# A change to a kernel

A Trainium2 kernel in Tile for eight cores. Each change is traced through the code before it is run; then its result is given, and at the end why.

## The inputs

From the reference program:

~~~python
kernel_name = 'mk_xattn_ffn_d1_seqx_r2_5c1a54'
~~~

The reference program's inputs, by name, type and shape, before any split over the cores:

~~~text
x: bfloat16 [2, 1024, 2048]
ctx_4096: bfloat16 [2, 2048, 2048]
L0_xattn_x1_scale: bfloat16 [1]
L0_xattn_x1_zp: bfloat16 [1]
L0_xattn_x2_scale: bfloat16 [1]
L0_xattn_x2_zp: bfloat16 [1]
L0_ffn_w_gate: bfloat16 [1024, 2048]
L0_ffn_s_wgate: bfloat16 [1024]
L0_ffn_w_up: bfloat16 [1024, 2048]
L0_ffn_s_wup: bfloat16 [1024]
L0_ffn_w_down: bfloat16 [2048, 1024]
L0_ffn_s_wdown: bfloat16 [2048]
L0_ffn_inv_gate: bfloat16 [2048]
L0_ffn_inv_up: bfloat16 [2048]
L0_ffn_inv_inter: bfloat16 [1024]
~~~

## The kernel

This version passes the check below.

~~~python
import concourse.bass as bass
import concourse.tile as tile
from concourse import mybir
from concourse.libnrt import (
    PhysicalAddress,
    get_dma_mask_from_physical,
    logical_to_physical_core_id,
)
from concourse.masks import make_identity
F32 = mybir.dt.float32
F16 = mybir.dt.float16
BF16 = mybir.dt.bfloat16
I16 = mybir.dt.int16
ALU = mybir.AluOpType
ACTF = mybir.ActivationFunctionType
GROUPS = [list(range(8))]
EPS = 1e-5
BIG = 1536.0
NT = 10
def input_shard_spec():
    eight = ("core_a", "core_b", "hbm")
    return {
        "x": ("core_a", ("core_b", "hbm"), None),
        "ctx_4096": ("core_a", None, None),
        "L0_ffn_w_gate": (eight, None),
        "L0_ffn_w_up": (eight, None),
        "L0_ffn_w_down": (eight, None),
    }
def kernel(tc, ins, outs):
    nc = tc.nc
    V, A, T, G = nc.vector, nc.scalar, nc.tensor, nc.gpsimd
    out = outs[0]
    x_d = ins["x"].rearrange("b s d -> (b s) d")
    ctx_d = ins["ctx_4096"].rearrange("b s d -> (b s) d")
    wg_d, wu_d, wd_d = ins["L0_ffn_w_gate"], ins["L0_ffn_w_up"], ins["L0_ffn_w_down"]
    out_v = out.rearrange("b s d -> (b s) d").rearrange("(r t p) c -> t p r c", r=8, t=2)
    P = tc.sbuf_pool(name="persist", bufs=1)
    TP = tc.psum_pool(name="tp", bufs=2)
    ACC = tc.psum_pool(name="acc", bufs=6)
    S4 = tc.sbuf_pool(name="s4", bufs=6)
    SM = tc.sbuf_pool(name="small", bufs=4)
    QT = tc.sbuf_pool(name="qt", bufs=4)
    WGU = tc.sbuf_pool(name="wgu", bufs=1)
    with tc.manual_schedule(), P as P, TP as TP, ACC as ACC, S4 as S4, SM as SM, QT as QT, WGU as WGU:
        bc = {}
        def row(t, n):
            w = t.shape[-1]
            G.memset(t[:, :].bitcast(F32), 0.0)
            nc.sync.dma_start(out=t[0:128:32, :], in_=ins["L0_ffn_" + n][:].unsqueeze(0).to_broadcast([4, w]))
        def spread(t):
            v = t[:, :].bitcast(F32)
            V.stream_shuffle(v, v, [0] * 32)
        x2 = [P.tile([128, 2048], F32, name=f"x2_{t}") for t in range(2)]
        x_t = [x2[t][:, 1024:2048].bitcast(BF16) for t in range(2)]
        for h in range(2):
            nc.sync.dma_start(out=x_t[0][:, h * 1024:(h + 1) * 1024], in_=x_d[0:128, h * 1024:(h + 1) * 1024])
        raw = P.tile([128, 4], BF16, name="rawsc")
        for i, n in enumerate(("x1_scale", "x2_scale", "x1_zp", "x2_zp")):
            nc.sync.dma_start(out=raw[:, i:i + 1], in_=ins["L0_xattn_" + n][:].unsqueeze(0).to_broadcast([128, 1]))
        nc.sync.dma_start(out=x_t[1], in_=x_d[128:256, :])
        rx0 = P.tile([128, 8192], BF16, name="rx0")
        rx1 = P.tile([128, 8192], BF16, name="rx1")
        ab = {}
        for i, n in enumerate(("inv_gate", "inv_up")):
            bc[n] = rx1[:, i * 2048:(i + 1) * 2048]
            ab[n] = rx1[:, (2 + i) * 2048:(3 + i) * 2048]
        id16 = P.tile([128, 128], F16, name="id16")
        idb = P.tile([128, 128], BF16, name="idb")
        make_identity(nc, idb[:])
        make_identity(nc, id16[:])
        half = P.tile([128, 1], F32, name="half")
        G.memset(half[:], -0.5)
        big = P.tile([128, 2], F32, name="big")
        G.memset(big[:, 0:1], BIG)
        G.memset(big[:, 1:2], -BIG)
        ones = P.tile([128, 1], F16, name="ones")
        G.memset(ones[:], 1.0)
        sc4 = P.tile([128, 4], F32, name="sc4")
        rs = P.tile([128, 2], F32, name="rs")
        nz1 = P.tile([128, 1], F32, name="nz1")
        s12 = P.tile([128, 1], F32, name="s12")
        nsz = P.tile([128, 1], F32, name="nsz")
        rs1, rs2 = rs[:, 0:1], rs[:, 1:2]
        z1, z2 = sc4[:, 2:3], sc4[:, 3:4]
        wps = TP.tile([128, 4, 128], F32, name="wps", tag="tps")
        for i in range(66):
            T.matmul(wps[:, 0, :], id16[:], id16[:], start=True, stop=True)
        rx0v = [rx0[:, i * 1024:(i + 1) * 1024] for i in range(8)]
        sh_g = [v.rearrange("p (k i) -> p k i", k=8) for v in rx0v[0:2]]
        sh_u = [v.rearrange("p (k i) -> p k i", k=8) for v in rx0v[2:4]]
        sh_d = [v.rearrange("p (a b c) -> p a b c", a=4, b=2) for v in rx0v[4:6]]
        rd = rx0v[6:8]
        def power(ve):
            r = SM.tile([128, 1], F32, name="rstd", tag="rstd")
            G.tensor_tensor(r[:], ve[:], half[:], ALU.pow)
            return r
        def stats_begin():
            return SM.tile([128, 4, 6], F32, name="st", tag="st")
        def stats_chunk(st, src, c):
            V.bn_stats(st[:, c, :], src[:, c * 512:(c + 1) * 512])
        def stats_end(st):
            mv = SM.tile([128, 2], F32, name="mv", tag="mv")
            V.bn_aggr(mv[:], st[:].rearrange("p a b -> p (a b)"))
            ve = SM.tile([128, 1], F32, name="ve", tag="ve")
            V.tensor_scalar(ve[:], mv[:, 1:2], EPS, None, ALU.add)
            return mv, power(ve)
        def transpose8(q, h, ident, dt):
            ps = TP.tile([128, 8, 128], dt, name="tps", tag="tps")
            for j in range(8):
                k = h * 8 + j
                T.transpose(ps[:, j, :], q[:, k * 128:(k + 1) * 128], ident[:])
            return ps
        x1T = [QT.tile([128, 16, 128], F16, name=f"x1T{t}", tag="qt") for t in range(2)]
        q1 = [S4.tile([128, 2048], F16, name=f"q1_{t}", tag="s4") for t in range(2)]
        def share(cc, sem, dst, src):
            return cc.remote_dma_broadcast_einops(dst, src, remote_sem=sem, repeat="R p c -> S p R c")
        def hs(h):
            return slice(h * 1024, (h + 1) * 1024)
        st = stats_begin()
        for c in range(4):
            stats_chunk(st, x_t[0], c)
        mv, rstd = stats_end(st)
        V.tensor_copy(sc4[:], raw[:])
        V.reciprocal(rs[:], sc4[:, 0:2])
        V.tensor_scalar(nz1[:], sc4[:, 2:3], -1.0, None, ALU.mult)
        V.tensor_tensor(s12[:], sc4[:, 0:1], sc4[:, 1:2], ALU.mult)
        V.scalar_tensor_tensor(nsz[:], s12[:], -1.0, sc4[:, 3:4], ALU.mult, ALU.mult)
        a0 = SM.tile([128, 1], F32, name="a", tag="a")
        b0 = SM.tile([128, 1], F32, name="b", tag="b")
        V.tensor_tensor(a0[:], rstd[:], rs1, ALU.mult)
        V.scalar_tensor_tensor(b0[:], mv[:, 0:1], a0[:, 0:1], z1, ALU.mult, ALU.subtract)
        def q1_p1(h, e=V):
            e.tensor_scalar(q1[0][:, hs(h)].bitcast(I16), x_t[0][:, hs(h)], a0[:, 0:1], b0[:, 0:1],
                            ALU.mult, ALU.subtract)
        def q1_p2(t, sl, e=V):
            e.tensor_scalar(q1[t][:, sl], q1[t][:, sl].bitcast(I16), 0.0, 255.0, ALU.max, ALU.min)
        sm1 = SM.tile([128, 2], F32, name="sm1", tag="sm1")
        nm1 = SM.tile([128, 1], F32, name="nm1", tag="nm1")
        ve1 = SM.tile([128, 1], F32, name="ve", tag="ve")
        A.activation(q1[1][:], x_t[1], ACTF.Identity, accum_out=sm1[:, 0:1])
        A.activation(nm1[:], sm1[:, 0:1], ACTF.Copy, scale=-1.0 / 2048)
        A.activation(q1[1][:], x_t[1], ACTF.Square, bias=nm1[:, 0:1], accum_out=sm1[:, 1:2])
        gW = [WGU.tile([128, 8, 8, 128], BF16, name=f"gw{p}") for p in range(2)]
        uW = [WGU.tile([128, 8, 8, 128], BF16, name=f"uw{p}") for p in range(2)]
        WS = (("g", "inv_gate"), ("u", "inv_up"))
        def ln2_head(t, st, meanwhile=None):
            mv, rstd = stats_end(st)
            if meanwhile:
                meanwhile()
            nb = SM.tile([128, 1], F32, name="nb", tag="b")
            V.scalar_tensor_tensor(nb[:], mv[:, 0:1], -1.0, rstd[:], ALU.mult, ALU.mult)
            xn = S4.tile([128, 2048], BF16, name="xn", tag="s4")
            an = S4.tile([128, 2048], BF16, name="an", tag="s4")
            A.activation(xn[:, hs(1)], x2[t][:, hs(1)], ACTF.Identity, scale=rstd[:, 0:1], bias=nb[:, 0:1])
            V.tensor_scalar(xn[:, hs(0)], x2[t][:, hs(0)], rstd[:, 0:1], nb[:, 0:1], ALU.mult, ALU.add)
            for h in range(2):
                V.tensor_scalar(an[:, hs(h)].bitcast(I16), xn[:, hs(h)].bitcast(I16), 0x7FFF, None, ALU.bitwise_and)
            return xn, an
        def ln2_scale(an, w, inv):
            q = S4.tile([128, 2048], F16, name="q2" + w, tag="s4")
            mx = SM.tile([128, 1], F32, name="mx", tag="mx")
            V.tensor_tensor_reduce(q[:].bitcast(BF16), an[:], ab[inv], 1.0, 0.0, ALU.mult, ALU.max, mx[:])
            sc = SM.tile([128, 1], F32, name="sc", tag="sc" + w)
            rq = SM.tile([128, 1], F32, name="rq", tag="rq")
            V.tensor_scalar(sc[:], mx[:], 1.0 / 127.0, 1e-8, ALU.mult, ALU.max)
            V.reciprocal(rq[:], sc[:])
            return q, sc, rq
        def ln2_q(xn, inv, q, rq, e1=G):
            for h in range(2):
                xs = S4.tile([128, 1024], F32, name="xs", tag="s4")
                (G, e1)[h].tensor_tensor(xs[:], xn[:, hs(h)], bc[inv][:, hs(h)], ALU.mult)
                A.activation(q[:, hs(h)].bitcast(I16), xs[:], ACTF.Copy, scale=rq[:, 0:1])
        def ln2_products(xn, inv, xs=None):
            xs = xs or [S4.tile([128, 1024], F32, name="xs", tag="s4")[:] for _ in range(2)]
            for h in range(2):
                G.tensor_tensor(xs[h], xn[:, hs(h)], bc[inv][:, hs(h)], ALU.mult)
            return xs
        def ln2_q_split(xs, q, rq):
            lo, hi = slice(0, 512), slice(512, 1024)
            A.activation(q[:, lo].bitcast(I16), xs[0][:, lo], ACTF.Copy, scale=rq[:, 0:1])
            V.tensor_scalar(q[:, hi].bitcast(I16), xs[0][:, hi], rq[:, 0:1], None, ALU.mult)
            A.activation(q[:, hs(1)].bitcast(I16), xs[1], ACTF.Copy, scale=rq[:, 0:1])
        def ln2_p2(q, hh=(0, 1)):
            for h in hh:
                V.tensor_copy(q[:, hs(h)], q[:, hs(h)].bitcast(I16))
        def ln2_t(q, qt, hh=(0, 1)):
            for h in hh:
                ps = transpose8(q, h, id16, F16)
                if h == 0:
                    V.tensor_copy(qt[:, 0:8, :], ps[:])
                else:
                    A.copy(qt[:, 8:16, :], ps[:])
        def new_qt(name):
            return QT.tile([128, 16, 128], F16, name=name, tag="qt")
        def mm_w(accs, qt, W, k, js):
            for j in js:
                T.matmul(accs[j][:], qt[:, k, :], W[k // 8][:, 4 * j:4 * j + 4, k % 8, :],
                         start=k == 0, stop=k == 15)
        def new_acc(n):
            return [ACC.tile([128, 512], F32, name="acc", tag="acc") for _ in range(n)]
        CP = tc.sbuf_pool(name="ctxp", bufs=1)
        with CP as CP:
            ctxA, ctxB = [None] * 16, [None] * 16
            def load(k, h):
                if h == 0 and k in (10, 12):
                    pair = S4.tile([128, 2048], F16, name="ctxP", tag="s4")
                    ctxA[k], ctxA[k + 1] = pair[:, 0:1024], pair[:, 1024:2048]
                if h == 0:
                    if not 10 <= k <= 13:
                        ctxA[k] = CP.tile([128, 1024], F16, name="ctxA", tag="ctxA", bufs=10)
                    ct = ctxA[k]
                else:
                    ct = CP.tile([128, 1024], F16, name=f"ctxB{k}")
                    ctxB[k] = ct
                nc.sync.dma_start(out=ct[:].bitcast(BF16), in_=ctx_d[k * 128:(k + 1) * 128, hs(h)])
            def p1(k, h, on_act):
                ct = (ctxA if h == 0 else ctxB)[k]
                r, i = ct[:].bitcast(BF16), ct[:].bitcast(I16)
                if on_act:
                    A.activation(i, r, ACTF.Identity, scale=rs2, bias=z2)
                else:
                    V.tensor_scalar(i, r, rs2, z2, ALU.mult, ALU.add)
            def p2(k, h):
                ct = (ctxA if h == 0 else ctxB)[k]
                V.tensor_scalar(ct[:], ct[:].bitcast(I16), 255.0, 0.0, ALU.min, ALU.max)
            def quant(k, h, on_act):
                p1(k, h, on_act)
                p2(k, h)
            acc0 = [ACC.tile([128, 512], F32, name="acc", tag="acc") for _ in range(4)]
            acc1 = [ACC.tile([128, 512], F32, name="acc", tag="acc") for _ in range(2)]
            def xmm(t, k, cs):
                acc = (acc0, acc1)[t]
                for c in cs:
                    src = ctxA[k] if c < 2 else ctxB[k]
                    T.matmul(acc[c][:], x1T[t][:, k, :], src[:, (c % 2) * 512:(c % 2 + 1) * 512],
                             start=k == 0, stop=k == (15 if t or c > 1 else 14))
            for k in range(2):
                load(k, 0)
                load(k, 1)
            q1_p1(0)
            q1_p1(1, G)
            q1_p2(0, hs(0))
            p1(0, 0, False)
            p2(0, 0)
            ps = transpose8(q1[0], 0, id16, F16)
            V.tensor_scalar(x1T[0][:, 0:8, :], ps[:], z1, None, ALU.subtract)
            p1(0, 1, False)
            p2(0, 1)
            def aabs(n):
                V.tensor_scalar(ab[n].bitcast(I16), bc[n].bitcast(I16), 0x7FFF, None, ALU.bitwise_and)
            on_act_b = (10, 12, 14, 15)
            def loads(k):
                if k < NT:
                    load(k, 0)
                    load(k, 1)
                elif k == NT:
                    for kk in range(NT, 16):
                        load(kk, 0)
            t1_next = 0
            def t1_mm(n):
                nonlocal t1_next
                for _ in range(n):
                    xmm(1, t1_next, range(2))
                    t1_next += 1
            def quant_slab(k, acts):
                for h in range(2):
                    p1(k, h, h in acts)
                for h in (1, 0):
                    p2(k, h)
            def keep_warm(n):
                for _ in range(n):
                    T.matmul(acc1[0][:, 0:128], id16[:], id16[:], start=True, stop=True)
            loads(2)
            loads(3)
            keep_warm(14)
            xmm(0, 0, range(4))
            keep_warm(14)
            p1(1, 0, False)
            V.tensor_scalar(ve1[:], sm1[:, 1:2], 1.0 / 2048, EPS, ALU.mult, ALU.add)
            r1 = power(ve1)
            q1_p2(0, hs(1), G)
            p1(1, 1, True)
            p2(1, 0)
            a1 = SM.tile([128, 1], F32, name="a", tag="a")
            b1 = SM.tile([128, 1], F32, name="b", tag="b")
            p2(1, 1)
            xmm(0, 1, range(4))
            loads(4)
            V.tensor_tensor(a1[:], r1[:], rs1, ALU.mult)
            V.scalar_tensor_tensor(b1[:], nm1[:], a1[:, 0:1], z1, ALU.mult, ALU.add)
            def q1_1(h):
                A.activation(q1[1][:, hs(h)].bitcast(I16), x_t[1][:, hs(h)], ACTF.Identity,
                             scale=a1[:, 0:1], bias=b1[:, 0:1])
            q1_1(0)
            p1(2, 0, False)
            p1(2, 1, False)
            p2(2, 0)
            p2(2, 1)
            xmm(0, 2, range(4))
            loads(5)
            p1(3, 0, True)
            q1_1(1)
            p1(3, 1, False)
            q1_p2(1, hs(0))
            tx = transpose8(q1[1], 0, id16, F16)
            p2(3, 1)
            p2(3, 0)
            V.tensor_scalar(x1T[1][:, 0:8, :], tx[:], z1, None, ALU.subtract)
            xmm(0, 3, range(4))
            t1_mm(3)
            loads(6)
            quant_slab(4, (0,))
            q1_p2(1, hs(1))
            xmm(0, 4, range(4))
            tx = transpose8(q1[1], 1, id16, F16)
            t1_mm(1)
            loads(7)
            quant_slab(5, (0,))
            xmm(0, 5, range(4))
            ps = transpose8(q1[0], 1, id16, F16)
            t1_mm(1)
            for k in range(6, NT):
                loads(k + 2)
                quant_slab(k, (0,))
                if k == 6:
                    A.activation(x1T[1][:, 8:16, :], tx[:], ACTF.Identity, bias=nz1[:, 0:1])
                if k == 7:
                    A.activation(x1T[0][:, 8:16, :], ps[:], ACTF.Identity, bias=nz1[:, 0:1])
                xmm(0, k, range(4))
                t1_mm(1)
            for k in range(NT, 16, 2):
                load(k, 1)
                load(k + 1, 1)
                p1(k, 0, True)
                p1(k + 1, 0, False)
                p2(k + 1, 0)
                p2(k, 0)
                xmm(0, k + 1, (0, 1))
                xmm(0, k, (0, 1))
                t1_mm(1)
            for src, at in ((wg_d, 0), (wu_d, 2048)):
                nc.sync.dma_start_transpose(out=rx0[:, at:at + 2048].rearrange("p (k i) -> p k i", k=16), in_=src[:, :])
            nc.sync.dma_start(out=bc["inv_gate"], in_=ins["L0_ffn_inv_gate"][:].unsqueeze(0).to_broadcast([128, 2048]))
            for i in range(2):
                nc.sync.dma_start(out=rd[i], in_=wd_d[i * 128:(i + 1) * 128, :])
            row(bc["inv_up"], "inv_up")
            def evac_x2(t, c, acc):
                sl = slice(c * 512, (c + 1) * 512)
                V.scalar_tensor_tensor(x2[t][:, sl], acc[:], s12[:, 0:1], x_t[t][:, sl], ALU.mult, ALU.add)
            st0 = stats_begin()
            for k in range(NT, 16):
                quant(k, 1, k in on_act_b)
                if k in (13, 14):
                    evac_x2(0, k - 13, acc0[k - 13])
                if k == 15:
                    stats_chunk(st0, x2[0], 0)
                    stats_chunk(st0, x2[0], 1)
                xmm(0, k, (2,))
                for kk in {13: (10, 11), 14: (12,), 15: (13, 14, 15)}.get(k, ()):
                    xmm(0, kk, (3,))
            COL = tc.collective(replica_groups=GROUPS, alternate_barrier_sems=True,
                                shared_outs=[w[:] for w in gW + uW], sems=8)
            cc = COL.__enter__()
            def share_w(i, w, sh):
                ks = slice(i % 2 * 4, i % 2 * 4 + 4)
                dst = w[:, :, ks, :]
                inc = share(cc, cc.sems[i], dst.rearrange("p r k i -> p r (k i)"),
                            sh[:, ks, :].rearrange("p k i -> p (k i)"))
                return i, inc, dst
            incs = [share_w(i, gW[i // 2], sh_g[i // 2]) for i in range(4)]
            def down_shard():
                for p in range(2):
                    ps = TP.tile([128, 4, 2, 128], BF16, name="tps", tag="tps")
                    for j in range(4):
                        for i in range(2):
                            T.transpose(ps[:, j, i, :], rd[i][:, (p * 4 + j) * 128:(p * 4 + j + 1) * 128], idb[:])
                    A.copy(sh_d[p], ps[:])
            beta = []
            def betas():
                for t in range(2):
                    pr = TP.tile([128, 1], F32, name="pr", tag="tps")
                    for k in range(16):
                        T.matmul(pr[:], x1T[t][:, k, :], ones[:], start=k == 0, stop=k == 15)
                    bt = P.tile([128, 1], F32, name=f"beta{t}")
                    A.activation(bt[:], pr[:], ACTF.Copy, scale=nsz[:, 0:1])
                    beta.append(bt)
            def evac_t1(*cs):
                for c in cs:
                    evac_x2(1, c, acc1[c])
                    stats_chunk(st1, x2[1], c)
            t1_mm(16 - t1_next)
            for c in (2, 3):
                evac_x2(0, c, acc0[c])
                stats_chunk(st0, x2[0], c)
                acc1.append(ACC.tile([128, 512], F32, name="acc", tag="acc"))
            xn0, an0 = ln2_head(0, st0, lambda: aabs("inv_gate"))
            for k in range(16):
                xmm(1, k, (2,))
            qg0, sg0, rqg0 = ln2_scale(an0, "g", "inv_gate")
            ln2_q_split(ln2_products(xn0, "inv_gate"), qg0, rqg0)
            ln2_p2(qg0, (0,))
            st1 = stats_begin()
            for k in range(12):
                xmm(1, k, (3,))
            evac_x2(1, 0, acc1[0])
            ln2_p2(qg0, (1,))
            tg0 = new_qt("tg0")
            ln2_t(qg0, tg0, (0,))
            for k in range(12, 16):
                xmm(1, k, (3,))
        DN = tc.sbuf_pool(name="dn", bufs=1)
        S2 = tc.sbuf_pool(name="s2p", bufs=4)
        with DN as DN, S2 as S2:
            dW = [DN.tile([128, 8, 1024], BF16, name=f"dn{p}") for p in range(2)]
            for n, w in (("s_wgate", 1024), ("s_wup", 1024), ("inv_inter", 1024), ("s_wdown", 2048)):
                bc[n] = DN.tile([128, w], BF16, name="bc_" + n)
            def bc_load(*names):
                for n in names:
                    w = bc[n].shape[-1]
                    nc.sync.dma_start(out=bc[n][:], in_=ins["L0_ffn_" + n][:].unsqueeze(0).to_broadcast([128, w]))
            def js_(j):
                return slice(j * 512, (j + 1) * 512)
            def inter_g(acc, sc):
                r = []
                for j in range(2):
                    g = S2.tile([128, 512], F32, name="g", tag="s2")
                    V.scalar_tensor_tensor(g[:], acc[j][:], sc[:, 0:1], bc["s_wgate"][:, js_(j)], ALU.mult, ALU.mult)
                    A.activation(g[:], g[:], ACTF.Silu)
                    r.append(g)
                return r
            def inter_pre(gs, sc):
                for j in range(2):
                    V.scalar_tensor_tensor(gs[j][:], gs[j][:], sc[:, 0:1], bc["s_wup"][:, js_(j)], ALU.mult, ALU.mult)
            def inter_begin():
                it = S4.tile([128, 1024], F32, name="it", tag="s4")
                mx = SM.tile([128, 4], F32, name="mx2", tag="mx2")
                return it, mx, [], {}
            def inter_u(state, accs, gs, *pieces):
                it, mx, done, us = state
                ps = []
                for acc, (lo, hi) in zip(accs, pieces):
                    j, a, b = lo // 512, lo % 512, (hi - 1) % 512 + 1
                    if j not in us:
                        us[j] = S2.tile([128, 512], F32, name="u", tag="s2")
                    u = us[j]
                    src = acc[:, 0:hi - lo]
                    V.tensor_tensor(u[:, a:b], src, gs[j][:, a:b], ALU.mult)
                    ps.append((lo, hi, u[:, a:b], it[:, lo:hi].bitcast(BF16)[:, 0:hi - lo]))
                for lo, hi, u, ib in ps:
                    V.tensor_scalar(ib, u, 10.0, -10.0, ALU.min, ALU.max)
                for lo, hi, u, ib in ps:
                    V.tensor_tensor(u, ib, bc["inv_inter"][:, lo:hi], ALU.mult)
                for lo, hi, u, ib in ps:
                    V.tensor_reduce(mx[:, len(done):len(done) + 1], u, mybir.AxisListType.X, ALU.max,
                                    apply_absolute_value=True)
                    done.append(lo)
            def inter_scale(state):
                it, mx, done, us = state
                sc = SM.tile([128, 1], F32, name="sci", tag="sci")
                rq = SM.tile([128, 1], F32, name="rq", tag="rq")
                V.tensor_reduce(sc[:], mx[:, 0:len(done)], mybir.AxisListType.X, ALU.max)
                V.tensor_scalar(sc[:], sc[:], 1.0 / 127.0, 1e-8, ALU.mult, ALU.max)
                V.reciprocal(rq[:], sc[:])
                qq = QT.tile([128, 16, 128], F16, name="qi", tag="qt")
                return sc, rq, qq, qq[:, 8:16, :].rearrange("p a b -> p (a b)")
            def inter_q(state, q, rq):
                us = state[3]
                V.tensor_scalar(q[:, js_(0)], us[0][:], rq[:, 0:1], BIG, ALU.mult, ALU.add)
                A.activation(q[:, js_(1)], us[1][:], ACTF.Identity, scale=rq[:, 0:1], bias=big[:, 0:1])
            def inter_t(q, qt, between=None):
                ps = []
                for h in range(2):
                    ps.append(TP.tile([128, 4, 128], F16, name="tps", tag="tps"))
                    for j in range(4):
                        T.transpose(ps[h][:, j, :], q[:, (h * 4 + j) * 128:(h * 4 + j + 1) * 128], id16[:])
                if between:
                    between()
                V.tensor_scalar(qt[:, 0:4, :], ps[0][:], BIG, None, ALU.subtract)
                A.activation(qt[:, 4:8, :], ps[1][:], ACTF.Identity, bias=big[:, 1:2])
            bc_load("s_wgate", "s_wup", "inv_inter")
            row(bc["s_wdown"], "s_wdown")
            incs += [share_w(4 + i, uW[i // 2], sh_u[i // 2]) for i in range(4)]
            ln2_t(qg0, tg0, (1,))
            stats_chunk(st1, x2[1], 0)
            for i, inc, dst in incs:
                cc.wait_inc(cc.sems[i], inc, acquire=[dst])
            spread(bc["inv_up"])
            A.activation(ab["inv_up"], bc["inv_up"], ACTF.Abs)
            acc = new_acc(2)
            for k in range(4):
                mm_w(acc, tg0, gW, k, (0, 1))
            down_shard()
            for k in range(4, 8):
                mm_w(acc, tg0, gW, k, (0, 1))
            betas()
            evac_t1(1)
            qu0, su0, rqu0 = ln2_scale(an0, "u", "inv_up")
            ln2_q(xn0, "inv_up", qu0, rqu0)
            for c in (2, 3):
                evac_x2(1, c, acc1[c])
                if c == 2:
                    stats_chunk(st1, x2[1], c)
                ln2_p2(qu0, (c - 2,))
            for k in range(8, 12):
                mm_w(acc, tg0, gW, k, (0, 1))
            tu0 = new_qt("tu0")
            ln2_t(qu0, tu0, (0,))
            for k in range(12, 14):
                mm_w(acc, tg0, gW, k, (0, 1))
            ln2_t(qu0, tu0, (1,))
            stats_chunk(st1, x2[1], 3)
            xn1, an1 = ln2_head(1, st1)
            for k in range(14, 16):
                mm_w(acc, tg0, gW, k, (0, 1))
            A.activation(half[:], half[:], ACTF.Silu)
            qg1, sg1, rqg1 = ln2_scale(an1, "g", "inv_gate")
            ln2_q_split(ln2_products(xn1, "inv_gate"), qg1, rqg1)
            accg = acc
            acc = new_acc(2)
            for k in range(12):
                mm_w(acc, tu0, uW, k, (0, 1))
            COL.__exit__(None, None, None)
            COL2 = tc.collective(replica_groups=GROUPS, alternate_barrier_sems=True,
                                 shared_outs=[d[:] for d in dW], sems=2)
            with COL2 as cc:
                incs = [share(cc, cc.sems[p], dW[p][:], sh_d[p].rearrange("p a b c -> p (a b c)"))
                        for p in range(2)]
                for p in range(2):
                    cc.wait_inc(cc.sems[p], incs[p], acquire=[dW[p][:]])
            xsu = ln2_products(xn1, "inv_up", [bc["inv_gate"].bitcast(F32), ab["inv_gate"].bitcast(F32)])
            xb = P.tile([128, 256], F32, name="xb")
            G.tensor_scalar(xb[:], x2[0][:, 1536:1792], beta[0][:, 0:1], None, ALU.add)
            ln2_p2(qg1, (0,))
            ln2_p2(qg1, (1,))
            tg1 = new_qt("tg1")
            ln2_t(qg1, tg1, (0,))
            for j in range(2):
                for k in range(12, 16):
                    mm_w(acc, tu0, uW, k, (j,))
                if j == 0:
                    ln2_t(qg1, tg1, (1,))
            gs0 = inter_g(accg, sg0)
            spread(bc["s_wdown"][:, hs(0)])
            inter_pre(gs0, su0)
            i0 = inter_begin()
            inter_u(i0, acc, gs0, (0, 512), (512, 1024))
            si0, rq0, ti0, q0 = inter_scale(i0)
            inter_q(i0, q0, rq0)
            spread(bc["s_wdown"][:, hs(1)])
            accg = new_acc(2)
            for j in range(2):
                for k in range(16):
                    mm_w(accg, tg1, gW, k, (j,))
                    if (j, k) == (1, 12):
                        inter_t(q0, ti0)
            qu1, su1, rqu1 = ln2_scale(an1, "u", "inv_up")
            for h in range(2):
                A.activation(qu1[:, hs(h)].bitcast(I16), xsu[h], ACTF.Copy, scale=rqu1[:, 0:1])
            tu1 = new_qt("tu1")
            def slots(w, n):
                return w.rearrange("p (r c) -> p r c", c=n)
            PARTS = [[], []]
            for t, widths in ((0, (512, 512, 256, 256, 256, 256)), (1, (256,) * 8)):
                bufs = ([w[:].rearrange("p a k c -> p (a k c)") for w in gW], [rx0[:], rx1[:]])[t]
                at = 0
                for w in widths:
                    b = bufs[at // 1024][:, at % 1024 * 8:(at % 1024 + w) * 8]
                    PARTS[t].append((slice(at, at + w), slots(b, w)))
                    at += w
            ob = [S4.tile([128, 2048], BF16, name=f"ob{t}", tag="s4") for t in range(2)]
            def down(t, i, qt, sc, cc, e=V):
                tmp = down_mm(t, i, qt, sc)
                down_send(t, i, tmp, cc, e)
            def down_on_pool(t, i, qt, sc, cc):
                sl, r = PARTS[t][i]
                tmp = S2.tile([128, 512], F32, name="otmp", tag="s2")
                o = tmp[:, 0:sl.stop - sl.start]
                a = down_acc(t, i, qt)
                A.activation(o, a[:, 0:sl.stop - sl.start], ACTF.Copy, scale=sc[:, 0:1])
                G.tensor_tensor(o, o, bc["s_wdown"][:, sl], ALU.mult)
                G.tensor_tensor(ob[t][:, sl], o, xb[:], ALU.add)
                send(t, i, cc)
            def down_acc(t, i, qt):
                sl, r = PARTS[t][i]
                n = sl.stop - sl.start
                a = new_acc(1)[0]
                for k in range(8):
                    v = dW[k // 4][:].rearrange("p r (k h) -> p r k h", k=4)
                    c0 = sl.start // 256
                    T.matmul(a[:, 0:n], qt[:, k, :], v[:, c0:c0 + n // 256, k % 4, :], start=k == 0, stop=k == 7)
                return a
            def down_mm(t, i, qt, sc, evac=True):
                sl, r = PARTS[t][i]
                n = sl.stop - sl.start
                a = down_acc(t, i, qt)
                tmp = S2.tile([128, 512], F32, name="otmp", tag="s2")
                def ev():
                    V.scalar_tensor_tensor(tmp[:, 0:n], a[:, 0:n], sc[:, 0:1], bc["s_wdown"][:, sl], ALU.mult, ALU.mult)
                if evac:
                    ev()
                    return tmp
                return tmp, ev
            def down_send(t, i, tmp, cc, e=V):
                sl, r = PARTS[t][i]
                n = sl.stop - sl.start
                e.scalar_tensor_tensor(ob[t][:, sl], tmp[:, 0:n], beta[t][:, 0:1], x2[t][:, sl], ALU.add, ALU.add)
                send(t, i, cc)
            def send(t, i, cc):
                sl, r = PARTS[t][i]
                sem, local = cc.sems[len(PARTS[0]) * t + i], cc.sems[-1]
                last = t == 1 and i == len(PARTS[1]) - 1
                for arm in tc.SwitchCoreId([mybir.EngineType.Pool, mybir.EngineType.SP]):
                    rank = arm.logical % 8
                    base = arm.logical - rank
                    dst = logical_to_physical_core_id(base, arm.node_id_4, trn_type="TRN2")
                    if rank:
                        pa = PhysicalAddress.from_phys(dst)
                        mask = get_dma_mask_from_physical(arm.pa.phys, dst)
                        cc.remote_dma_fused([bass.RemoteDMATransfer(
                            dma_engine_mask=mask,
                            srcs=[ob[t][:, sl]],
                            dsts=[bass.Dst(r[:, rank, :], rid=pa.rid, pnc=pa.pnc, write_sem=sem.sem)])],
                            local_sem=local)
                        if last:
                            cc.wait_inc(local, sum(map(len, PARTS)) * bin(mask).count("1"), acquire_for_writing=[o[:] for o in ob],
                                        block_collective=True)
                    else:
                        if not t and not i:
                            cc.wait_entry_barrier(synchronizes=[p[1] for ps in PARTS for p in ps])
                        n = 0
                        for q in range(1, 8):
                            src = logical_to_physical_core_id(base + q, arm.node_id_4, trn_type="TRN2")
                            n += bin(get_dma_mask_from_physical(src, dst)).count("1")
                        nc.sync.dma_start(out=out_v[t, :, 0, sl], in_=ob[t][:, sl])
                        cc.wait_inc(sem, n, acquire=[r])
                        nc.sync.dma_start(out=out_v[t, :, 1:, sl], in_=r[:, 1:, :])
            with tc.collective(replica_groups=GROUPS, alternate_barrier_sems=True,
                               shared_outs=[w[:] for w in gW + [rx0, rx1]], sems=sum(map(len, PARTS)) + 1) as cc:
                down(0, 0, ti0, si0, cc)
                tmp, ev = down_mm(0, 1, ti0, si0, False)
                ln2_p2(qu1, (0,))
                ev()
                ln2_p2(qu1, (1,))
                down_send(0, 1, tmp, cc)
                mids = [(2,) + down_mm(0, 2, ti0, si0, False)]
                ln2_t(qu1, tu1)
                mids.append((3,) + down_mm(0, 3, ti0, si0, False))
                gs1 = inter_g(accg, sg1)
                for i, tmp, ev in mids:
                    ev()
                    down_send(0, i, tmp, cc)
                inter_pre(gs1, su1)
                acc = new_acc(3)
                i1 = inter_begin()
                for k in range(16):
                    mm_w(acc, tu1, uW, k, (0,))
                inter_u(i1, acc[0:1], gs1, (0, 512))
                for h, (b0, b1) in enumerate(((4, 6), (6, 8))):
                    for k in range(16):
                        T.matmul(acc[1 + h][:, 0:(b1 - b0) * 128], tu1[:, k, :],
                                 uW[k // 8][:, b0:b1, k % 8, :], start=k == 0, stop=k == 15)
                    inter_u(i1, acc[1 + h:2 + h], gs1, (b0 * 128, b1 * 128))
                down_on_pool(0, 4, ti0, si0, cc)
                a3 = down_acc(0, 5, ti0)
                tmp = S2.tile([128, 512], F32, name="otmp", tag="s2")
                o = tmp[:, 0:256]
                A.activation(o, a3[:, 0:256], ACTF.Copy, scale=si0[:, 0:1])
                G.tensor_tensor(o, o, bc["s_wdown"][:, PARTS[0][5][0]], ALU.mult)
                si1, rq1, ti1, q1i = inter_scale(i1)
                us = i1[3]
                for a, b in ((0, 256), (256, 512)):
                    V.tensor_scalar(q1i[:, a:b], us[0][:, a:b], rq1[:, 0:1], BIG, ALU.mult, ALU.add)
                V.tensor_scalar(q1i[:, 512:640], us[1][:, 0:128], rq1[:, 0:1], BIG, ALU.mult, ALU.add)
                A.activation(q1i[:, 640:1024], us[1][:, 128:512], ACTF.Identity, scale=rq1[:, 0:1], bias=big[:, 0:1])
                ps = [TP.tile([128, 4, 128], F16, name="tps", tag="tps")[:, 0:2, :] for _ in range(2)]
                ps += [a[:, 0:128].bitcast(F16).rearrange("p (a b) -> p a b", a=2) for a in new_acc(2)]
                for j in range(8):
                    T.transpose(ps[j // 2][:, j % 2, :], q1i[:, j * 128:(j + 1) * 128], id16[:])
                for j in range(3):
                    V.tensor_scalar(ti1[:, 2 * j:2 * j + 2, :], ps[j], BIG, None, ALU.subtract)
                A.activation(ti1[:, 6:8, :], ps[3], ACTF.Identity, bias=big[:, 1:2])
                down_send(0, 5, tmp, cc)
                for i in range(len(PARTS[1])):
                    down(1, i, ti1, si1, cc)
~~~

## The check

Each version is built for the chip and then run in the instruction-level simulator with its race detector on. The run must end, and the outputs must be finite and agree with the reference within bounds. A version can fail by a data race, a semaphore race, a deadlock, NaN or inf, wrong values, a read of memory that it has not written, or a refusal by the build. The simulator fills memory that was never written with NaN and refuses most reads of bytes that still belong to an earlier tile. Tile gives a tile its slot at its first write; tiles of one tag take their slots in the order in which the code first writes them, while other ready work may be reordered; a deadlock over slots is found when the kernel is built.

## Change 1, to the kernel above

~~~diff
--- before.py
+++ after.py
@@ -435,6 +435,21 @@
                 it = S4.tile([128, 1024], F32, name="it", tag="s4")
                 mx = SM.tile([128, 4], F32, name="mx2", tag="mx2")
                 return it, mx, [], {}
+            def inter_u1(state, acc, gs, lo, hi):
+                it, mx, done, us = state
+                j, a, b, n = lo // 512, lo % 512, (hi - 1) % 512 + 1, hi - lo
+                if j not in us:
+                    us[j] = S2.tile([128, 512], F32, name="u", tag="s2")
+                u = us[j][:, a:b]
+                ib = it[:, lo:hi].bitcast(BF16)[:, 0:n]
+                ua = it[:, lo:hi].bitcast(BF16)[:, n:2 * n]
+                V.tensor_tensor(u, acc[:, 0:n], gs[j][:, a:b], ALU.mult)
+                V.tensor_scalar(ib, u, 10.0, -10.0, ALU.min, ALU.max)
+                G.tensor_tensor(u, ib, bc["inv_inter"][:, lo:hi], ALU.mult)
+                V.tensor_scalar(ua.bitcast(I16), ib.bitcast(I16), 0x7FFF, None, ALU.bitwise_and)
+                V.tensor_tensor_reduce(ua, ua, ai[:, lo:hi], 1.0, 0.0, ALU.mult, ALU.max,
+                                       mx[:, len(done):len(done) + 1])
+                done.append(lo)
             def inter_u(state, accs, gs, *pieces):
                 it, mx, done, us = state
                 ps = []
@@ -454,11 +469,13 @@
                     V.tensor_reduce(mx[:, len(done):len(done) + 1], u, mybir.AxisListType.X, ALU.max,
                                     apply_absolute_value=True)
                     done.append(lo)
-            def inter_scale(state):
+            def inter_scale(state, between=None):
                 it, mx, done, us = state
                 sc = SM.tile([128, 1], F32, name="sci", tag="sci")
                 rq = SM.tile([128, 1], F32, name="rq", tag="rq")
                 V.tensor_reduce(sc[:], mx[:, 0:len(done)], mybir.AxisListType.X, ALU.max)
+                if between:
+                    between()
                 V.tensor_scalar(sc[:], sc[:], 1.0 / 127.0, 1e-8, ALU.mult, ALU.max)
                 V.reciprocal(rq[:], sc[:])
                 qq = QT.tile([128, 16, 128], F16, name="qi", tag="qt")
@@ -556,6 +573,8 @@
             qu1, su1, rqu1 = ln2_scale(an1, "u", "inv_up")
             for h in range(2):
                 A.activation(qu1[:, hs(h)].bitcast(I16), xsu[h], ACTF.Copy, scale=rqu1[:, 0:1])
+            ai = DN.tile([128, 1024], BF16, name="ai")
+            A.activation(ai[:], bc["inv_inter"][:], ACTF.Abs)
             tu1 = new_qt("tu1")
             def slots(w, n):
                 return w.rearrange("p (r c) -> p r c", c=n)
@@ -571,15 +590,6 @@
             def down(t, i, qt, sc, cc, e=V):
                 tmp = down_mm(t, i, qt, sc)
                 down_send(t, i, tmp, cc, e)
-            def down_on_pool(t, i, qt, sc, cc):
-                sl, r = PARTS[t][i]
-                tmp = S2.tile([128, 512], F32, name="otmp", tag="s2")
-                o = tmp[:, 0:sl.stop - sl.start]
-                a = down_acc(t, i, qt)
-                A.activation(o, a[:, 0:sl.stop - sl.start], ACTF.Copy, scale=sc[:, 0:1])
-                G.tensor_tensor(o, o, bc["s_wdown"][:, sl], ALU.mult)
-                G.tensor_tensor(ob[t][:, sl], o, xb[:], ALU.add)
-                send(t, i, cc)
             def down_acc(t, i, qt):
                 sl, r = PARTS[t][i]
                 n = sl.stop - sl.start
@@ -654,19 +664,21 @@
                 i1 = inter_begin()
                 for k in range(16):
                     mm_w(acc, tu1, uW, k, (0,))
-                inter_u(i1, acc[0:1], gs1, (0, 512))
+                inter_u1(i1, acc[0], gs1, 0, 512)
                 for h, (b0, b1) in enumerate(((4, 6), (6, 8))):
                     for k in range(16):
                         T.matmul(acc[1 + h][:, 0:(b1 - b0) * 128], tu1[:, k, :],
                                  uW[k // 8][:, b0:b1, k % 8, :], start=k == 0, stop=k == 15)
-                    inter_u(i1, acc[1 + h:2 + h], gs1, (b0 * 128, b1 * 128))
-                down_on_pool(0, 4, ti0, si0, cc)
+                    inter_u1(i1, acc[1 + h], gs1, b0 * 128, b1 * 128)
+                tmp4, ev4 = down_mm(0, 4, ti0, si0, False)
                 a3 = down_acc(0, 5, ti0)
                 tmp = S2.tile([128, 512], F32, name="otmp", tag="s2")
                 o = tmp[:, 0:256]
                 A.activation(o, a3[:, 0:256], ACTF.Copy, scale=si0[:, 0:1])
+                si1, rq1, ti1, q1i = inter_scale(i1, ev4)
+                G.tensor_tensor(ob[0][:, PARTS[0][4][0]], tmp4[:, 0:256], xb[:], ALU.add)
+                send(0, 4, cc)
                 G.tensor_tensor(o, o, bc["s_wdown"][:, PARTS[0][5][0]], ALU.mult)
-                si1, rq1, ti1, q1i = inter_scale(i1)
                 us = i1[3]
                 for a, b in ((0, 256), (256, 512)):
                     V.tensor_scalar(q1i[:, a:b], us[0][:, a:b], rq1[:, 0:1], BIG, ALU.mult, ALU.add)
~~~

### Trace

1. The hunks, in order.
 - New `inter_u1`: one piece of the intermediate. It uses `it` (tag s4), `u` (tag s2), one acc bank, column `len(done)` of `mx`, and a new operand `ai`. The multiply by `inv_inter` goes to Pool, and the maximum goes to a `tensor_tensor_reduce`.
 - `inter_scale` gains a `between` hook after its first reduce.
 - `ai` is a new DN tile, [128,1024] BF16, written by ScalarE Abs.
 - `down_on_pool` is removed.
 - The tail calls `inter_u1` three times. Part 4 is evacuated by `ev4` on VectorE inside `inter_scale`, its add and `send(0, 4, cc)` follow, and the Pool multiply of part 5 stays behind that send.

2. Does `ai` fit? Bytes per partition, small tiles padded to 32.
 - P: x2 16384, rx0 and rx1 32768, two identities 512, nine small tiles (raw, half, big, ones, sc4, rs, nz1, s12, nsz) 288, two betas 64, xb 1024. Sum 51040.
 - S4: 6 × 4096 = 24576. QT: 4 × 4096 = 16384. WGU: 4 × 16384 = 65536.
 - SM: 13 tags of 32 plus st at 96 is 512; times 4 is 2048.
 - Common sum: 159584.
 - DN was 32768 + 3 × 2048 + 4096 = 43008 and becomes 45056. S2 is 4 × 2048 = 8192. Together 53248, total 212832.
 - The Trainium skill's SBUF page leaves about 208 KiB. The total is about at that limit.
 - The ctx phase gives an independent measure: CP holds 10 + 16 tiles of 2048 = 53248, the same figure over the same common pools. The new phase therefore peaks exactly where the ctx phase already peaks, and it fits.

3. Who writes `ai` before it is read? `A.activation(ai[:], bc["inv_inter"][:], ACTF.Abs)` writes all 1024 columns. Its source comes from `bc_load("s_wgate", "s_wup", "inv_inter")`, a broadcast to all 128 partitions, so no `spread` is missing. `inter_u1` is defined earlier but first called inside the last collective, after `ai` is bound. The name `ai` is used for nothing else in the kernel.

4. Indices of the three pieces.
 - (0,512): j=0, a=0, b=511+1=512, n=512. `it[:, 0:512].bitcast(BF16)` has 1024 elements; ib is 0:512, ua is 512:1024.
 - (512,768): j=1, a=0, b=255+1=256, n=256. The view has 512 elements, ib 0:256, ua 256:512.
 - (768,1024): j=1, a=256, b=512. `us[1]` already exists, so the same tile gets its second half.
 ib and ua are disjoint in every piece, and neither leaves its own window of `it`. The mx columns written are 0, 1 and 2, and `mx[:, 0:len(done)]` reads exactly those three.

5. Is the arithmetic equivalent? The old maximum was over |ib·inv| in fp32. The new one clears ib's sign bit as I16, multiplies by |inv| and takes the maximum with start 0. Since |ib|·|inv| = |ib·inv|, the exact products agree. `ua` is BF16, so if the accumulator took rounded values, the scale would move by at most about 0.2 to 0.4 percent. 127 times that is about half a step, and the true scale is also used in dequantisation, so the outcome stays consistent. Rounding by Pool rather than VectorE of one fp32 product changes nothing visible.

6. Legality. Could the in-place `tensor_tensor_reduce(ua, ua, ai[...])` misread? Output and first input are the identical pattern, each element is read before its own write, and a two-tensor op has no 2-port mode, so the skill's VectorE warning about split halves and partial overlap does not reach it. All operands are SBUF and start at partition 0. The mask op is 16-bit to 16-bit. Its one-source form may run two ports, but ib and ua do not overlap. Pool's `tensor_tensor(u, ib, inv_inter)` has no PSUM operand. The acc bank is read by VectorE only, one PSUM input.

7. Orders between Pool and VectorE on one piece. VectorE writes u from PSUM, then ib from u. Pool overwrites u from ib, so it needs the clamp finished: a read-after-write on ib and write-after-read on u, both visible in access patterns and tracked by Tile. Concurrently VectorE only reads ib and writes ua. `V.tensor_scalar(q1i[:, a:b], us[0][:, a:b], ...)` reads what Pool wrote, again a tracked edge, as is ScalarE's read of `us[1][:, 128:512]`, which spans two Pool writes. Nothing is left unordered.

8. The s2 slots, four of them, by first write: otmp(0,0), otmp(0,1), g0, g1, otmp(0,2), otmp(0,3), u0, u1, then part 5's `tmp` (ScalarE), then `tmp4` (in `ev4`). The last two changed places against their `tile()` calls. u0 and u1 follow the release of otmp(0,2) and otmp(0,3) by `down_send`. `tmp` can take g0's slot after piece one, `tmp4` g1's after piece three. All those reads precede `ev4` on VectorE and need neither new tile. Then otmp(1,0) waits for u0 or tmp4, both read by then. No cycle.

9. The acc banks, six. acc[0..2], a04 and a05 are five. The two transpose banks need the sixth plus acc[0], which piece one has released. a04 is now held until `ev4`, but `ev4` waits on the a04 matmuls, which stand ahead of the transposes on TensorE. The transposes wait for q1i, which comes after `ev4` on VectorE. The chain goes one way.

10. Pool's queue. After `send(0,3)` come three multiplies, then the add, `send(0, 4, cc)`, the part 5 multiply, and later `down_send(0, 5, ...)`. Might rank 0, waiting inside a send for its peers, starve a peer? A peer's send of part i waits for nothing printed on rank 0's later work, so the new multiplies only run late. Sends 4 then 5 keep their semaphore indices 4 and 5, and each part is sent once, so `sum(map(len, PARTS))` still matches.

11. Part 4's value. PARTS[0] starts are 0, 512, 1024, 1280, 1536, 1792. Part 4 is 1536:1792, which is xb's slice. `tmp4[:, 0:256]` is a·si0·s_wdown, then plus xb = x2 + beta. The same sum as the removed helper, which had this single caller. `ev4` writes tmp4 before the Pool add in code order.

12. Weighing. No fault was found. The tightest place is SBUF, at 212832 bytes, closed by the equal ctx-phase peak. The riskiest new access is Pool's in-place write of `u` while VectorE works on the same piece, closed by `V.tensor_scalar(ib, u, ...)` preceding it as a tracked edge. The forecast is that the check will be met.

Verdict before the run: it passes the check (chance of passing: 88 in 100).

### Result

The version passed the check.

## Why change 1 passed

A near version failed with a data race:

~~~text
concourse.bass_interp.WorkerRaceCondition: Worker process crashed during simulation: 1 (exit code 1)
Worker 1 raised bass_rust.RaceCondition: Multi-core race on rx1_128: prior op issued by core 0, current op issued by core 1 (detected on core 0)
WRITE(rx1_128) without proper synchronization with prior op READ(rx1_128) which is core 0 DVE instruction #166, but this WRITE is only synchronized with core 0 DVE instructions through #147.
[cut]
~~~

From that version to this one:

~~~diff
--- before.py
+++ after.py
@@ -448,5 +448,5 @@
                 G.tensor_tensor(u, ib, bc["inv_inter"][:, lo:hi], ALU.mult)
                 V.tensor_scalar(ua.bitcast(I16), ib.bitcast(I16), 0x7FFF, None, ALU.bitwise_and)
-                V.tensor_tensor_reduce(ua, ua, ab["inv_up"][:, lo:hi], 1.0, 0.0, ALU.mult, ALU.max,
+                V.tensor_tensor_reduce(ua, ua, ai[:, lo:hi], 1.0, 0.0, ALU.mult, ALU.max,
                                        mx[:, len(done):len(done) + 1])
                 done.append(lo)
@@ -574,5 +574,6 @@
             for h in range(2):
                 A.activation(qu1[:, hs(h)].bitcast(I16), xsu[h], ACTF.Copy, scale=rqu1[:, 0:1])
-            A.activation(ab["inv_up"][:, 0:1024], bc["inv_inter"][:], ACTF.Abs)
+            ai = DN.tile([128, 1024], BF16, name="ai")
+            A.activation(ai[:], bc["inv_inter"][:], ACTF.Abs)
             tu1 = new_qt("tu1")
             def slots(w, n):
~~~

The place that could most easily break is where |inv_inter| is kept. `ab["inv_up"]` is `rx1[:, 6144:8192]`, and `rx1` is in the last collective's `shared_outs`. Part 7 of t=1 (columns 1792:2048) lands in those same columns on rank 0. Rank 1's slot there is `rx1[:, 6400:6656]`, which is `ab["inv_up"]` columns 256:512.

The near version put |inv_inter| in `ab["inv_up"][:, 0:1024]`, and `inter_u1` read it inside the collective. The last collective, which has the landing buffers in its `shared_outs`, is opened before those reads in the code, and rank 0's ready signal to its peers likely goes out at that opening. The message fits: core 1's write to `rx1_128` is ordered with core 0's DVE only through #147, while the read is #166. It does not print the reading instruction; likely it is the `V.tensor_tensor_reduce` of the piece (0, 512), whose columns cover rank 1's slot.

This version has `ai = DN.tile([128, 1024], BF16, name="ai")`. It is private to the core and no peer writes it, so the late reads need no ordering against peers. The deciding rule, that local reads of what a landing buffer held before must precede the signal that lets peers write, comes from the code and the message.

The trace in hindsight. Steps 2 and 3 (the private, fitting `ai` tile) and the local checks in 4 to 9 and 11 carried the forecast; 159584 and 212832 recount correctly. No step examined `rx1` as a peer-written buffer: step 7 closed "Nothing is left unordered" after tracing one core only. That is true here, but it misses the central risk.

Step 10 is false of Pool's queue at sends 4 and 5 in "rank 0, waiting inside a send for its peers": `cc.wait_inc(sem, n, acquire=[r])` itself holds no engine; it orders later reads and writes of `r`, such as the store behind it.

Step 5's effect of bf16 rounding and step 6's extension of "no 2-port mode" to `tensor_tensor_reduce` were guesses. The pass settles the space, slot and value doubts for the simulator; neither guess was run on a chip.

To carry over. When a change adds a late local read of scratch memory, check whether that memory overlaps a collective's landing buffers, and whether the read precedes the signal that lets peers write there.
